# A change to a kernel

A Trainium2 kernel in Tile for eight cores. Each change is traced through the code before it is run; then its result is given, and at the end why.

## The inputs

From the reference program:

~~~python
kernel_name = 'mk_xattn_ffn_d2_seqx_r4_66ac8f'
~~~

The reference program's inputs, by name, type and shape, before any split over the cores:

~~~text
x: bfloat16 [2, 1024, 256]
ctx_1024: bfloat16 [2, 64, 256]
L0_xattn_W_q: bfloat16 [256, 256]
L0_xattn_W_k: bfloat16 [256, 256]
L0_xattn_W_v: bfloat16 [256, 256]
L0_xattn_W_fc: bfloat16 [256, 256]
L0_ffn_gate_w: bfloat16 [8, 256]
L0_ffn_experts_gate_up: bfloat16 [8, 704, 256]
L0_ffn_experts_down: bfloat16 [8, 256, 352]
L0_ffn_shared_gate_w: bfloat16 [704, 256]
L0_ffn_shared_up_w: bfloat16 [704, 256]
L0_ffn_shared_down_w: bfloat16 [256, 704]
L0_ffn_shared_expert_gate_w: bfloat16 [1, 256]
L1_xattn_Wq: bfloat16 [256, 256]
L1_xattn_bq: bfloat16 [256]
L1_xattn_Wk: bfloat16 [256, 256]
L1_xattn_bk: bfloat16 [256]
L1_xattn_Wv: bfloat16 [256, 256]
L1_xattn_bv: bfloat16 [256]
L1_xattn_Wo: bfloat16 [256, 256]
L1_xattn_bo: bfloat16 [256]
L1_ffn_Wr: bfloat16 [8, 256]
L1_ffn_A: bfloat16 [8, 64, 256]
L1_ffn_Bw: bfloat16 [8, 256, 64]
~~~

## The kernel

This version passes the check below.

~~~python
from concourse import mybir
import concourse.bass as bass
from concourse.masks import make_identity
from concourse.replica_groups import CoreAddress, get_dma_mask_from_physical, logical_to_physical_core_id
AF = mybir.ActivationFunctionType
OP = mybir.AluOpType
BF = mybir.dt.bfloat16
F32 = mybir.dt.float32
AX = mybir.AxisListType
ET = mybir.EngineType
D = 256
E = 8
NI = 704
LNEXP = "natural_log_exp_and_others"
def input_shard_spec():
    return {
        "x": ("core_a", ("core_b", "hbm"), None),
        "ctx_1024": ("core_a", None, None),
    }
def kernel(tc, ins, outs):
    nc = tc.nc
    with (
        tc.sbuf_pool(name="w", bufs=1) as W,
        tc.sbuf_pool(name="t", bufs=2) as T,
        tc.psum_pool(name="big", bufs=5) as PB,
        tc.psum_pool(name="sm", bufs=2) as PS,
        tc.psum_pool(name="acc", bufs=1) as PA,
        tc.manual_schedule(engines={ET.PE, ET.Activation, ET.DVE, ET.Pool, ET.SP}),
    ):
        Kern(tc, ins, outs, W, T, PB, PS, PA).run()
class Kern:
    def __init__(self, tc, ins, outs, W, T, PB, PS, PA):
        self.tc, self.nc, self.ins, self.out = tc, tc.nc, ins, outs[0]
        self.W, self.T, self.PB, self.PS, self.PA = W, T, PB, PS, PA
    def sm(self, shape, dt=F32):
        return self.PS.tile(shape, dt, name="sm", tag="sm")
    def big(self, shape, dt=F32):
        return self.PB.tile(shape, dt, name="big", tag="b")
    def loads(self):
        nc, W, ins = self.nc, self.W, self.ins
        act, sp, pool, dve = nc.scalar, nc.sync, nc.gpsimd, nc.vector
        self.x0 = [W.tile([128, D], BF, name=f"x0_{t}") for t in range(2)]
        for t in range(2):
            act.dma_start(out=self.x0[t][:], in_=ins["x"][0, 128 * t:128 * t + 128, :])
        act.preload_act_table_set(LNEXP)
        self.ctxT = W.tile([128, 2, 64], BF, name="ctxT")
        sp.dma_start_transpose(out=self.ctxT[:], in_=ins["ctx_1024"][0])
        def wT(name, key):
            t = W.tile([128, 2, 256], BF, name=name)
            sp.dma_start_transpose(out=t[:], in_=ins[key][:, :])
            return t
        self.wk0 = wT("wk0", "L0_xattn_W_k")
        self.wq0 = wT("wq0", "L0_xattn_W_q")
        self.wv0 = wT("wv0", "L0_xattn_W_v")
        self.wo0 = wT("wo0", "L0_xattn_W_fc")
        self.warm = W.tile([128, 512], BF, name="warm")
        dve.memset(self.warm[:], 0.0)
        self.eps = W.tile([128, 1], F32, name="eps")
        dve.memset(self.eps[:], 1e-5)
        self.ident = W.tile([128, 128], BF, name="ident")
        make_identity(nc, self.ident[:])
        self.identf = W.tile([128, 128], F32, name="identf")
        make_identity(nc, self.identf[:])
        bsel = W.tile([128, 8, 2], F32, name="bsel")
        dve.memset(bsel[:], 0.0)
        dve.memset(bsel[0:1, 0:4, 0:1], 1.0)
        dve.memset(bsel[0:1, 4:8, 1:2], 1.0)
        self.e0 = W.tile([128, 2, 128], F32, name="e0")
        dve.tensor_copy(self.e0[:].unsqueeze(1), bsel[:, bass.ds(self.pid, 1), :].unsqueeze(3).broadcast_to([128, 1, 2, 128]))
        hm = W.tile([128, 8], BF, name="hmask")
        pool.memset(hm[:], 0.25)
        pool.affine_select(out=hm[:], in_=hm[:], compare_op=OP.is_ge, fill=0.0, base=0, pattern=[[-16, 8]], channel_multiplier=1)
        pool.affine_select(out=hm[:], in_=hm[:], compare_op=OP.is_ge, fill=0.0, base=15, pattern=[[16, 8]], channel_multiplier=-1)
        self.hm = hm
        self.mask2 = W.tile([128, 2], F32, name="mask2")
        dve.reduce_sum(self.mask2[:], hm[:].rearrange("p (j a) -> p a j", a=2), AX.X)
        self.sel4 = W.tile([128, 4], BF, name="sel4")
        dve.reduce_max(self.sel4[:], hm[:].rearrange("p (j a) -> p j a", a=2), AX.X)
        self.ones4 = W.tile([4, 1], BF, name="ones4")
        dve.memset(self.ones4[:], 1.0)
        self.vbd = []
        for l in range(2):
            vbd = W.tile([128, 8, 34], BF, name=f"vbd{l}")
            pool.memset(vbd[:], 0.0)
            pool.memset(vbd[0:64, :, 32:33], 1.0)
            pool.memset(vbd[64:128, :, 33:34], 1.0)
            self.vbd.append(vbd)
        gw = W.tile([9, 256], BF, name="gw")
        pool.dma_start(out=gw[0:8, :], in_=ins["L0_ffn_gate_w"][:, :])
        pool.dma_start(out=gw[8:9, :], in_=ins["L0_ffn_shared_expert_gate_w"][:, :])
        self.gw = gw
        self.loads1(True)
        self.sele = W.tile([128, 9 * 128], BF, name="sele")
        pool.memset(self.sele[:], 1.0)
        pool.affine_select(out=self.sele[:], in_=self.sele[:], compare_op=OP.is_ge, fill=0.0, base=0, pattern=[[1, 9 * 128]], channel_multiplier=-128)
        pool.affine_select(out=self.sele[:], in_=self.sele[:], compare_op=OP.is_ge, fill=0.0, base=127, pattern=[[-1, 9 * 128]], channel_multiplier=128)
        self.wTt = W.tile([128, 256], BF, name="wTt")
        dve.memset(self.wTt[:], 0.0)
        self.guT = W.tile([128, 2, E * NI], BF, name="guT")
        self.guP = W.tile([128, 2, 2, 4, 128], BF, name="guP")
        self.guQ = W.tile([128, 2, 2, 2, 128], BF, name="guQ")
        self.sgT = W.tile([128, 2, NI], BF, name="sgT")
        self.suT = W.tile([128, 2, NI], BF, name="suT")
        self.edT = [W.tile([128, 2, 512], BF, name=f"edT{i}") for i in range(4)]
        self.edL = W.tile([128, 8, 256], BF, name="edL")
        self.edR = W.tile([128, 2, 256], BF, name="edR")
        self.sdT = W.tile([128, 5, 256], BF, name="sdT")
        self.sdL = W.tile([128, 1, 256], BF, name="sdL")
        gu_flat = ins["L0_ffn_experts_gate_up"].rearrange("e i f -> (e i) f")
        ed_flat = ins["L0_ffn_experts_down"].rearrange("e h i -> (e h) i")
        def gu(e, n):
            sp.dma_start_transpose(out=self.guT[:, :, e * NI:(e + n) * NI], in_=gu_flat[e * NI:(e + n) * NI, :])
        def ed(i):
            sp.dma_start_transpose(out=self.edT[i][:], in_=ed_flat[i * 512:(i + 1) * 512, 0:256])
        def edl(i):
            out = self.edL[:, 4 * i:4 * i + 4].rearrange("p e h -> p (e h)").unsqueeze(1)
            sp.dma_start_transpose(out=out, in_=ed_flat[i * 1024:(i + 1) * 1024, 224:352])
        gu(0, 1), gu(1, 1), gu(2, 2), gu(4, 2), ed(0), gu(6, 2), ed(1), ed(2)
        sp.dma_start_transpose(out=self.sgT[:], in_=ins["L0_ffn_shared_gate_w"][:, :])
        sp.dma_start_transpose(out=self.suT[:], in_=ins["L0_ffn_shared_up_w"][:, :])
        ed(3), edl(0), edl(1)
        sp.dma_start_transpose(out=self.sdT[:], in_=ins["L0_ffn_shared_down_w"][:, 0:640])
        sp.dma_start_transpose(out=self.sdL[:], in_=ins["L0_ffn_shared_down_w"][:, 576:704])
    def loads1(self, first=False):
        nc, W, ins = self.nc, self.W, self.ins
        pool = nc.gpsimd
        def ld(name, shape, src):
            t = W.tile(shape, BF, name=name)
            pool.dma_start(out=t[:], in_=src)
            return t
        def wN(name, key):
            return ld(name, [128, 2, 256], ins[key][:, :].rearrange("(c p) o -> p c o", p=128))
        if first:
            self.wk1 = wN("wk1", "L1_xattn_Wk")
            self.wq1 = wN("wq1", "L1_xattn_Wq")
            self.bq = ld("bq", [128, 2], ins["L1_xattn_bq"][:].rearrange("(c p) -> p c", p=128))
            self.wv1 = wN("wv1", "L1_xattn_Wv")
            self.bv = ld("bv", [128, 256], ins["L1_xattn_bv"][:].partition_broadcast(128))
            return
        self.wo1 = wN("wo1", "L1_xattn_Wo")
        self.bo = ld("bo", [128, 256], ins["L1_xattn_bo"][:].partition_broadcast(128))
        self.wr = ld("wr", [8, 256], ins["L1_ffn_Wr"][:, :])
        self.An = ld("An", [128, 4, 256], ins["L1_ffn_A"].rearrange("(c e) r f -> (e r) c f", e=2))
        self.Bn = W.tile([128, 2, E, 64], BF, name="Bn")
        for c in range(2):
            pool.dma_start(out=self.Bn[:, c], in_=ins["L1_ffn_Bw"].rearrange("e (c p) r -> c p e r", p=128)[c])
        self.every = [W.tile([128, 7, 256], BF, name=f"every{t}") for t in range(2)]
        self.y = [W.tile([128, D], BF, name=f"y{t}") for t in range(2)]
        for t in range(2):
            pool.memset(self.every[t][:], 0.0)
        self.cen = W.tile([128, 2, 256], BF, name="cen")
        pool.memset(self.cen[:], -1.0 / D)
        for c in range(2):
            pool.affine_select(out=self.cen[:, c], in_=self.cen[:, c], compare_op=OP.not_equal, fill=1.0 - 1.0 / D, base=128 * c, pattern=[[-1, 256]], channel_multiplier=1)
    def warmup(self, n):
        p = self.PA.tile([128, 512], F32, name="wrm", tag="acc")
        for _ in range(n):
            self.nc.tensor.matmul(p[:], self.warm[:, 0:128], self.warm[:], start=True, stop=True)
    def ctx_prep(self):
        dve, W = self.nc.vector, self.W
        ctxT = self.ctxT
        cm = W.tile([128, 2], F32, name="cm")
        dve.reduce_sum(cm[:], ctxT[:], AX.X)
        self.ctxc = W.tile([128, 2, 64], BF, name="ctxc")
        dve.scalar_tensor_tensor(self.ctxc[:], cm[:].unsqueeze(2).broadcast_to([128, 2, 64]), -1.0 / 64, ctxT[:], OP.mult, OP.add)
        self.ctxT2 = W.tile([128, 2, 2, 64], BF, name="ctxT2")
        dve.tensor_copy(self.ctxT2[:], ctxT[:].unsqueeze(2).broadcast_to([128, 2, 2, 64]))
    def ctx_k(self, l, wk):
        pe, dve = self.nc.tensor, self.nc.vector
        kp = self.sm([128, 2, 64])
        for c in range(2):
            for f in range(2):
                pe.matmul(kp[:, c], wk[:, f, 128 * c:128 * c + 128], self.ctxc[:, f, :], start=f == 0, stop=f == 1)
        kb = self.W.tile([128, 2, 2, 64], BF, name=f"kb{l}")
        dve.tensor_tensor(
            kb[:],
            kp[:].unsqueeze(2).broadcast_to([128, 2, 2, 64]),
            self.mask2[:].unsqueeze(1).unsqueeze(3).broadcast_to([128, 2, 2, 64]),
            OP.mult,
        )
        return kb
    def ctx_v(self, l, wv, bv):
        pe, dve, act = self.nc.tensor, self.nc.vector, self.nc.scalar
        vbd = self.vbd[l]
        vp = self.sm([128, 256])
        for f in range(2):
            pe.matmul(vp[:], self.ctxT2[:, f].rearrange("p a k -> p (a k)"), wv[:, f, :], start=f == 0, stop=f == 1)
        vv = vp[:].rearrange("p (t d) -> p t d", d=32)
        for a in range(2):
            r, cs = slice(64 * a, 64 * a + 64), slice(16 * a, 16 * a + 16)
            if bv is None:
                dve.tensor_copy(vbd[r, :, cs], vv[r, :, cs])
            else:
                bb = bv[:].rearrange("p (t d) -> p t d", d=32)
                dve.tensor_tensor(vbd[r, :, cs], vv[r, :, cs], bb[r, :, cs], OP.add)
        return vbd
    def ln_dve(self, S, x, again=False):
        dve, T = self.nc.vector, self.T
        S["x"] = x
        st = T.tile([128, 6], F32, name="st")
        if not again:
            S["mv"] = T.tile([128, 2], F32, name="mv")
        dve.bn_stats(st[:], x)
        dve.bn_aggr(S["mv"][:], st[:])
    def ln_act(self, S, again=False):
        act, T = self.nc.scalar, self.T
        ls = T.tile([128, 1], F32, name="ls")
        if not again:
            S["rs"] = T.tile([128, 1], F32, name="rs", bufs=4)
        rs = S["rs"]
        act.activation(ls[:], S["mv"][:, 1:2], AF.Ln, bias=self.eps[:])
        act.activation(rs[:], ls[:], AF.Exp, scale=-0.5)
    def ln_apply(self, S, name):
        xl = S["xl"] = self.T.tile([128, D], BF, name=name)
        self.nc.vector.tensor_scalar(xl[:], S["x"], S["mv"][:, 0:1], S["rs"][:], OP.subtract, OP.mult)
    def transpose2(self, x, name, eng):
        p = self.sm([128, 2, 128], BF)
        for c in range(2):
            self.nc.tensor.transpose(p[:, c], x[:, 128 * c:128 * c + 128], self.ident[:])
        o = self.T.tile([128, 2, 128], BF, name=name)
        eng(o[:], p[:])
        return o
    def at_q(self, S, wq, bq, ps=None):
        pe = self.nc.tensor
        qp = (ps or self.sm)([128, 2, 128])
        for c in range(2):
            for f in range(2):
                pe.matmul(qp[:, c], wq[:, f, 128 * c:128 * c + 128], S["xT"][:, f], start=f == 0, stop=f == 1)
        q = S["q"] = self.T.tile([128, 2, 128], BF, name="q")
        if bq is None:
            self.nc.vector.tensor_copy(q[:], qp[:])
        else:
            self.nc.vector.tensor_tensor(q[:], qp[:], bq[:].unsqueeze(2).broadcast_to([128, 2, 128]), OP.add)
    def at_s(self, S, kb, lo=0, hi=4):
        pe, act = self.nc.tensor, self.nc.scalar
        if lo == 0:
            S["pT"] = self.T.tile([128, 4, 2, 128], BF, name="pT")
        pT = S["pT"]
        for j in range(lo, hi):
            r = slice(32 * j, 32 * j + 32)
            sT = self.big([128, 2, 128])
            for c in range(2):
                pe.matmul(sT[:, c], kb[r, c].rearrange("p a k -> p (a k)"), S["q"][r, c], start=True, stop=True)
            act.activation(pT[:, j], sT[:], AF.Exp)
    def bound_a(self, l, wq, bq):
        pe, dve, W = self.nc.tensor, self.nc.vector, self.W
        gp = self.gp = self.big([128, 2, 128])
        for c in range(2):
            for f in range(2):
                w = wq[:, f, 128 * c:128 * c + 128]
                pe.matmul(gp[:, c], w, w, start=f == 0, stop=f == 1)
        self.bsel = None
        if bq is not None:
            self.bsel = W.tile([128, 2, 4], BF, name=f"bsel{l}")
            dve.tensor_tensor(self.bsel[:], self.sel4[:].unsqueeze(1).broadcast_to([128, 2, 4]), bq[:].unsqueeze(2).broadcast_to([128, 2, 4]), OP.mult)
    def bound_a2(self, l):
        gm = self.gm = self.W.tile([128, 2, 128], BF, name=f"gm{l}")
        self.nc.vector.tensor_tensor(
            gm[:].rearrange("p c (h d) -> p c h d", d=16),
            self.gp[:].rearrange("p c (h d) -> p c h d", d=16),
            self.hm[:].unsqueeze(1).unsqueeze(3).broadcast_to([128, 2, 8, 16]),
            OP.mult,
        )
    def bound_b(self, l, kb):
        vp = self.vp = self.big([128, 2, 128])
        for c in range(2):
            self.nc.tensor.matmul(vp[:, c], self.gm[:, c], kb[:, c].rearrange("p a k -> p (a k)"), start=True, stop=True)
    def bound_b2(self, l, kb):
        self.pr = self.W.tile([128, 2, 128], BF, name=f"pr{l}")
        self.nc.vector.tensor_tensor(self.pr[:], self.vp[:], kb[:].rearrange("p c a k -> p c (a k)"), OP.mult)
    def bound_c(self, l, kb):
        pe = self.nc.tensor
        n = 1 if self.bsel is None else 2
        qd = self.qd = (self.big if l == 0 else self.sm)([4, n, 256])
        pe.matmul(qd[:, 0], self.sel4[:], self.pr[:].rearrange("p c k -> p (c k)"), start=True, stop=True)
        if n == 2:
            for c in range(2):
                pe.matmul(qd[:, 1, 128 * c:128 * c + 128], self.bsel[:, c], kb[:, c].rearrange("p a k -> p (a k)"), start=True, stop=True)
    def bound_c2(self, l):
        dve, W, qd = self.nc.vector, self.W, self.qd
        mx = W.tile([4, 2], F32, name=f"mx{l}")
        dve.reduce_max(mx[:, 0:1], qd[:, 0], AX.X)
        if self.bsel is not None:
            b2 = W.tile([4, 256], F32, name=f"b2{l}")
            self.nc.scalar.activation(b2[:], qd[:, 1], AF.Square)
            dve.reduce_max(mx[:, 1:2], b2[:], AX.X)
            dve.scalar_tensor_tensor(mx[:, 0:1], mx[:, 1:2], 32.0 / 8352.0, mx[:, 0:1], OP.mult, OP.add)
        self.over = W.tile([4, 1], BF, name=f"over{l}")
        dve.tensor_scalar(self.over[:], mx[:, 0:1], 6400.0 / 8352.0, None, OP.is_gt)
    def bound_d(self, l):
        cnt = (self.big if l == 0 else self.sm)([1, 1])
        self.nc.tensor.matmul(cnt[:], self.over[:], self.ones4[:], start=True, stop=True)
        self.fl = self.W.tile([1, 1], mybir.dt.int32, name=f"fl{l}")
        self.nc.vector.tensor_copy(self.fl[:], cnt[:])
    def load_flag(self):
        return self.nc.values_load(self.fl[0:1, 0:1], engines=[ET.PE, ET.Activation, ET.DVE], min_val=0, max_val=4)
    def at_safe(self, S, kb, vbd):
        pe, dve, act, T = self.nc.tensor, self.nc.vector, self.nc.scalar, self.T
        sps = [self.big([128, 2, 128]) for _ in range(2)]
        pp = self.big([128, 2, 128], BF)
        for j in range(4):
            r = slice(32 * j, 32 * j + 32)
            sp_ = sps[j % 2]
            for c in range(2):
                pe.matmul(sp_[:, c], S["q"][r, c], kb[r, c].rearrange("p a k -> p (a k)"), start=True, stop=True)
            heads = sp_[:].rearrange("p c (a k) -> p (c a) k", a=2)
            m = T.tile([128, 4], F32, name="msafe", bufs=1)
            dve.reduce_max(m[:], heads, AX.X)
            d = T.tile([128, 4, 64], F32, name="dsafe", bufs=1)
            dve.tensor_tensor(d[:], heads, m[:].unsqueeze(2).broadcast_to([128, 4, 64]), OP.subtract)
            P = T.tile([128, 2, 128], BF, name="Psafe", bufs=1)
            act.activation(P[:].rearrange("p c k -> p (c k)"), d[:].rearrange("p h k -> p (h k)"), AF.Exp)
            for c in range(2):
                pe.transpose(pp[:, c], P[:, c], self.ident[:])
            dve.tensor_copy(S["pT"][:, j], pp[:])
        o = S["o"]
        self.at_v(S, vbd, o)
    def at_v(self, S, vbd, o=None):
        self.at_v_mm(S, vbd)
        self.at_v_n(S, o)
    def at_v_mm(self, S, vbd):
        pe = self.nc.tensor
        np_ = S["np"] = self.sm([128, 8, 34])
        for j in range(4):
            for c in range(2):
                pe.matmul(np_[:, 4 * c + j], S["pT"][:, j, c], vbd[:, 4 * c + j], start=True, stop=True)
    def at_v_n(self, S, o=None):
        dve, np_ = self.nc.vector, S["np"]
        rc = self.T.tile([128, 8, 2], F32, name="rc")
        dve.reciprocal(rc[:], np_[:, :, 32:34])
        if o is None:
            o = S["o"] = self.T.tile([128, D], BF, name="o")
        dve.tensor_tensor(
            o[:].rearrange("p (t a d) -> p t a d", a=2, d=16),
            np_[:, :, 0:32].rearrange("p t (a d) -> p t a d", d=16),
            rc[:].unsqueeze(3).broadcast_to([128, 8, 2, 16]),
            OP.mult,
        )
    def at_o(self, S, wo, res, name, dt=F32, x=None):
        pe, dve = self.nc.tensor, self.nc.vector
        fp = self.sm([128, D])
        for c in range(2):
            pe.matmul(fp[:], S["oT"][:, c], wo[:, c], start=c == 0, stop=c == 1)
        if x is None:
            x = self.W.tile([128, D], dt, name=name)
        dve.tensor_tensor(x[:], fp[:], res, OP.add)
        return x
    def router_prep(self):
        act, W = self.nc.scalar, self.W
        gs = W.tile([9, 1], F32, name="gs")
        gcp = W.tile([9, 256], BF, name="gcp")
        act.activation(gcp[:], self.gw[:], AF.Copy, scale=-1.0 / D, accum_out=gs[:])
        self.gc = W.tile([9, 256], F32, name="gc")
        act.activation(self.gc[:], self.gw[:], AF.Identity, bias=gs[:])
    def router_prep2(self):
        pe, act, W, gc = self.nc.tensor, self.nc.scalar, self.W, self.gc
        gp = self.big([128, 2, 16])
        for c in range(2):
            pe.transpose(gp[:, c, 0:9], gc[:, 128 * c:128 * c + 128], self.identf[0:9, 0:9])
        self.gT = W.tile([128, 2, 9], F32, name="gT")
        act.copy(self.gT[:], gp[:, :, 0:9])
    def router_t(self, S):
        p = self.sm([128, 2, 128])
        for c in range(2):
            self.nc.tensor.transpose(p[:, c], S["x1"][:, 128 * c:128 * c + 128], self.identf[:])
        S["x1Tp"] = p
    def router_tc(self, S, again=False):
        if not again:
            S["x1T"] = self.T.tile([128, 2, 128], F32, name="x1T")
        self.nc.scalar.copy(S["x1T"][:], S["x1Tp"][:])
    def router_mm(self, S, t):
        for f in range(2):
            self.nc.tensor.matmul(self.lp[:, t, 0:9], S["x1T"][:, f], self.gT[:, f], start=f == 0, stop=f == 1)
    def router_w(self, A, B):
        dve, act, T = self.nc.vector, self.nc.scalar, self.T
        lg = self.lg = T.tile([128, 2, 9], F32, name="lg")
        for t, S in ((0, A), (1, B)):
            dve.tensor_scalar(lg[:, t], self.lp[:, t, 0:9], S["rs"][:], None, OP.mult)
        m8 = T.tile([128, 2, 8], F32, name="m8")
        for t in range(2):
            dve.max(m8[:, t], lg[:, t, 0:8])
        d = T.tile([128, 2, 9], F32, name="dl")
        dve.tensor_copy(d[:, :, 8:9], lg[:, :, 8:9])
        dve.tensor_tensor(d[:, :, 0:8], lg[:, :, 0:8], m8[:, :, 0:1].broadcast_to([128, 2, 8]), OP.subtract)
        th = self.th = T.tile([128, 2, 9], F32, name="th")
        act.activation(th[:], d[:], AF.Tanh, scale=0.5)
        self.msk = T.tile([128, 2, 8], F32, name="msk")
        dve.tensor_tensor(self.msk[:], lg[:, :, 0:8], m8[:, :, 1:2].broadcast_to([128, 2, 8]), OP.is_ge)
    def router_w2(self, step):
        dve, T = self.nc.vector, self.T
        if step == 1:
            dve.tensor_tensor(self.w9[:, :, 0:8], self.e2[:], self.rc[:].unsqueeze(2).broadcast_to([128, 2, 8]), OP.mult)
            return
        th = self.th
        w9 = self.w9 = T.tile([128, 2, 9], BF, name="w9")
        a = T.tile([128, 2, 8], F32, name="ra")
        dve.tensor_scalar(a[:], th[:, :, 0:8], -1.0, 1.0, OP.mult, OP.add)
        dve.tensor_scalar(w9[:, :, 8:9], th[:, :, 8:9], 0.5, 0.5, OP.mult, OP.add)
        r = T.tile([128, 2, 8], F32, name="rr")
        dve.reciprocal(r[:], a[:])
        ex = T.tile([128, 2, 8], F32, name="ex")
        dve.scalar_tensor_tensor(ex[:], th[:, :, 0:8], 1.0, r[:], OP.add, OP.mult)
        sm = T.tile([128, 2], F32, name="smx")
        dve.reduce_sum(sm[:], ex[:], AX.X)
        e2 = T.tile([128, 2, 8], F32, name="e2")
        dve.tensor_tensor(e2[:], ex[:], self.msk[:], OP.mult)
        rc = T.tile([128, 2], F32, name="rcx")
        dve.reciprocal(rc[:], sm[:])
        self.e2, self.rc = e2, rc
    def router_b(self, k):
        pe, act = self.nc.tensor, self.nc.scalar
        if k == -1:
            wp = self.sm([9, 2, 128], BF)
            for t in range(2):
                pe.transpose(wp[:, t], self.w9[:, t], self.ident[:])
            act.copy(self.wTt[0:9], wp[:].rearrange("p t n -> p (t n)"))
            self.wB = self.W.tile([128, 9, 2, 128], BF, name="wB")
            return
        n = 1 if k == 4 else 2
        bp = self.sm([128, 2, 256])
        for j in range(n):
            e = 2 * k + j
            pe.matmul(bp[:, j], self.sele[:, 128 * e:128 * e + 128], self.wTt[:], start=True, stop=True)
        act.copy(self.wB[:, 2 * k:2 * k + n].rearrange("p e t n -> p e (t n)"), bp[:, 0:n])
    def gu(self, S, g):
        self.gu_mm(S, g)
        self.gu_h(S, g)
    def gu_w(self, u, j, f, up):
        if u < 4:
            o = (2 * u + j // 2) * NI + up * 352 + 128 * (j % 2)
            return self.guT[:, f, o:o + 128]
        if u == 4:
            return self.guP[:, f, up, j]
        if u == 5 and j < 2:
            return self.guQ[:, f, up, j]
        o = [0, 128, 256, 384, 512, 576][j - 2 if u == 5 else j + 2]
        return (self.suT if up else self.sgT)[:, f, o:o + 128]
    def gu_rest(self, n, k, eng):
        w = 128 // n
        out = (self.guP if n == 2 else self.guQ)[:, :, :, k].rearrange("p f u (e i) -> p f u e i", i=w)
        src = self.guT[:].rearrange("p f (e u i) -> p f u e i", e=E, u=2)[:, :, :, n * k:n * k + n, 288 if n == 2 else 256:352 if n == 2 else 288]
        eng.tensor_copy(out, src)
    def gu_mm(self, S, u):
        pe, act, T = self.nc.tensor, self.nc.scalar, self.T
        gps, ups = self.big([128, 4, 128]), self.big([128, 4, 128])
        for dst, up in ((gps, 0), (ups, 1)):
            for j in range(4):
                for f in range(2):
                    pe.matmul(dst[:, j], self.gu_w(u, j, f, up), S["x2T"][:, f], start=f == 0, stop=f == 1)
        sg = T.tile([128, 4, 128], BF, name="sg", bufs=4)
        act.activation(sg[:], gps[:], AF.Silu)
        S["gu", u] = sg, ups
    def gu_h(self, S, u):
        sg, ups = S.pop(("gu", u))
        hu = self.T.tile([128, 4, 128], BF, name="hu", bufs=8)
        self.nc.vector.tensor_tensor(hu[:], sg[:], ups[:], OP.mult)
        S["hu", u] = hu
    def hw(self, S, u, eng):
        t, hT = S["t"], S["hT"]
        hu = S.pop(("hu", u))
        if u < 4:
            eng.tensor_tensor(
                hT[:, 4 * u:4 * u + 4].rearrange("p (e j) n -> p e j n", j=2),
                hu[:].rearrange("p (e j) n -> p e j n", j=2),
                self.wB[:, 2 * u:2 * u + 2, t].unsqueeze(2).broadcast_to([128, 2, 2, 128]),
                OP.mult,
            )
        elif u == 4:
            eng.tensor_tensor(hT[:, 16:20], hu[:], self.wX[:, 0:4, t], OP.mult)
        else:
            lo = 0
            if u == 5:
                eng.tensor_tensor(hT[:, 20:22], hu[:, 0:2], self.wX[:, 4:6, t], OP.mult)
                lo = 2
            eng.tensor_tensor(hT[:, 4 * u + lo:4 * u + 4], hu[:, lo:4], self.wB[:, 8:9, t].broadcast_to([128, 4 - lo, 128]), OP.mult)
    def mixed_gates(self, n, eng):
        if n == 2:
            self.wX = self.W.tile([128, 6, 2, 128], BF, name="wX")
        w = 128 // n
        for b in range(n):
            r = slice(w * b, w * b + w)
            eng.tensor_copy(self.wX[r, 0:4] if n == 2 else self.wX[r, 4:6], self.wB[r, b:8:n])
    def ed_quads(self, g, eng):
        for b in (1, 3, 0, 2):
            eng.tensor_copy(self.edR[32 * b:32 * b + 32, g], self.edL[32:64, 4 * g + b])
    def ed_pairs(self, g, eng):
        eng.tensor_copy(self.edL[0:64, 4 * g + 1:4 * g + 4:2], self.edL[64:128, 4 * g:4 * g + 4:2])
    def down(self, S, lo, hi):
        for i in range(lo, hi):
            lh = S["hT"][:, i]
            if i < 16:
                e, j = divmod(i, 2)
                rhs = self.edT[e // 2][:, j, 256 * (e % 2):256 * (e % 2) + 256]
            elif i < 20:
                rhs = self.edL[:, 2 * (i - 16) + 1]
            elif i < 22:
                rhs = self.edR[:, i - 20]
            elif i < 27:
                rhs = self.sdT[:, i - 22]
            else:
                rhs, lh = self.sdL[64:128, 0], S["hT"][64:128, i]
            self.nc.tensor.matmul(S["acc"][:], lh, rhs, start=i == 0, stop=i == 27)
    def l1_prep(self, step):
        pe, dve, act, pool, W = self.nc.tensor, self.nc.vector, self.nc.scalar, self.nc.gpsimd, self.W
        if step == 0:
            self.kb1 = self.ctx_k(1, self.wk1)
            self.ctx_v(1, self.wv1, self.bv)
        elif step in (1, 2):
            if step == 1:
                self.BT = W.tile([128, 4, 256], BF, name="BT")
            bp = self.big([128, 2, 256], BF)
            for c in range(2):
                for j in range(2):
                    e = 4 * (step - 1) + 2 * j
                    pe.transpose(bp[:, j, 128 * c:128 * c + 128], self.Bn[:, c, e:e + 2].rearrange("p e r -> p (e r)"), self.ident[:])
            act.copy(self.BT[:, 2 * step - 2:2 * step], bp[:])
        elif step == 30:
            self.sA = W.tile([128, 4], F32, name="sA")
            self.scr = W.tile([128, 256], BF, name="scr")
            for j in range(2):
                act.activation(self.scr[:], self.An[:, j], AF.Copy, accum_out=self.sA[:, j:j + 1])
        elif step == 31:
            sA, scr = self.sA, self.scr
            for j in range(2, 4):
                act.activation(scr[:], self.An[:, j], AF.Copy, accum_out=sA[:, j:j + 1])
            self.sw = W.tile([8, 1], F32, name="sw")
            act.activation(scr[0:8], self.wr[:], AF.Copy, accum_out=self.sw[:])
        elif step == 32:
            sA, sw = self.sA, self.sw
            self.Ac = W.tile([128, 4, 256], BF, name="Ac")
            nA = W.tile([128, 4], F32, name="nA")
            pool.tensor_scalar(nA[:], sA[:], -1.0 / D, None, OP.mult)
            pool.tensor_tensor(self.Ac[:], self.An[:], nA[:].unsqueeze(2).broadcast_to([128, 4, 256]), OP.add)
            nw = W.tile([8, 1], F32, name="nw")
            pool.tensor_scalar(nw[:], sw[:], -1.0 / D, None, OP.mult)
            self.wrc = W.tile([8, 256], F32, name="wrc")
            pool.tensor_tensor(self.wrc[:], self.wr[:], nw[:].broadcast_to([8, 256]), OP.add)
        elif step == 4:
            rp = self.sm([128, 2, 8])
            for c in range(2):
                pe.transpose(rp[:, c], self.wrc[:, 128 * c:128 * c + 128], self.identf[0:8, 0:8])
            self.wrT = W.tile([128, 2, 8], BF, name="wrT")
            act.copy(self.wrT[:], rp[:])
    def run(self):
        nc, tc, W, T = self.nc, self.tc, self.W, self.T
        pe, dve, act, pool, sp = nc.tensor, nc.vector, nc.scalar, nc.gpsimd, nc.sync
        self.pid = dve.partition_id()
        A, B = {"t": 0}, {"t": 1}
        TT = ((0, A), (1, B))
        self.loads()
        self.warmup(6)
        for t, S in TT:
            self.ln_dve(S, self.x0[t][:])
            self.ln_act(S)
        self.ctx_prep()
        for t, S in TT:
            self.ln_apply(S, "xl")
        A["xT"] = self.transpose2(A["xl"], "xT", act.copy)
        kb0 = self.ctx_k(0, self.wk0)
        B["xT"] = self.transpose2(B["xl"], "xT", act.copy)
        self.bound_a(0, self.wq0, None)
        self.at_q(A, self.wq0, None)
        self.bound_a2(0)
        self.at_q(B, self.wq0, None)
        self.router_prep()
        self.at_s(A, kb0)
        self.ctx_v(0, self.wv0, None)
        self.bound_b(0, kb0)
        self.bound_b2(0, kb0)
        self.at_s(B, kb0)
        self.at_v(A, self.vbd[0])
        self.at_v_mm(B, self.vbd[0])
        self.bound_c(0, kb0)
        self.at_v_n(B)
        self.bound_c2(0)
        A["oT"] = self.transpose2(A["o"], "oT", act.copy)
        self.router_prep2()
        A["x1"] = self.at_o(A, self.wo0, self.x0[0][:], "x1_0")
        self.kb1 = self.ctx_k(1, self.wk1)
        B["oT"] = self.transpose2(B["o"], "oT", act.copy)
        self.bound_d(0)
        self.bound_a(1, self.wq1, self.bq)
        self.bound_a2(1)
        B["x1"] = self.at_o(B, self.wo0, self.x0[1][:], "x1_1")
        flag0 = self.load_flag()
        with tc.If(flag0 != 0):
            for t, S in TT:
                self.at_safe(S, kb0, self.vbd[0])
                S["oT"] = self.transpose2(S["o"], "oT", act.copy)
                self.at_o(S, self.wo0, self.x0[t][:], None, x=S["x1"])
        for t, S in TT:
            self.router_t(S)
            self.ln_dve(S, S["x1"][:])
        self.lp = self.sm([128, 2, 16])
        for t, S in TT:
            self.router_tc(S)
            self.ln_act(S)
        act.preload_act_table_set("silu_and_others")
        self.bound_b(1, self.kb1)
        self.bound_b2(1, self.kb1)
        for t, S in TT:
            self.ln_apply(S, "xl")
        for t, S in TT:
            self.router_mm(S, t)
            S["x2T"] = self.transpose2(S["xl"], f"x2T{t}", dve.tensor_copy)
            S["hT"] = W.tile([128, 28, 128], BF, name=f"hT{t}")
        self.router_w(A, B)
        self.gu_mm(A, 0)
        self.gu_mm(B, 0)
        self.gu_h(A, 0)
        self.router_w2(0)
        self.router_w2(1)
        self.gu_h(B, 0)
        self.gu(A, 1)
        self.router_b(-1)
        self.loads1()
        self.gu_rest(2, 0, pool)
        self.gu_rest(2, 1, pool)
        self.gu_rest(4, 0, pool)
        self.gu_rest(2, 2, pool)
        self.gu_rest(2, 3, pool)
        self.gu_rest(4, 1, pool)
        self.gu(B, 1)
        self.router_b(0)
        self.hw(A, 0, dve)
        A["acc"] = self.PA.tile([128, D], F32, name="accA", tag="acc")
        self.gu(A, 2)
        self.router_b(1)
        self.hw(B, 0, dve)
        self.hw(A, 1, dve)
        self.gu(B, 2)
        self.router_b(2)
        self.router_b(3)
        self.hw(B, 1, pool)
        self.down(A, 0, 4)
        self.gu(A, 3)
        self.router_b(4)
        self.ctx_v(1, self.wv1, self.bv)
        self.hw(A, 2, dve)
        self.down(A, 4, 8)
        self.gu(B, 3)
        self.hw(B, 2, pool)
        self.mixed_gates(2, dve)
        self.mixed_gates(4, pool)
        self.l1_prep(30)
        self.gu(A, 4)
        self.bound_c(1, self.kb1)
        self.hw(A, 3, dve)
        self.bound_c2(1)
        self.down(A, 8, 12)
        self.gu(B, 4)
        self.hw(B, 3, pool)
        self.l1_prep(31)
        self.ed_quads(0, pool)
        self.gu(A, 5)
        self.hw(A, 4, dve)
        self.down(A, 12, 16)
        self.ed_quads(1, pool)
        self.ed_pairs(0, dve)
        self.ed_pairs(1, dve)
        self.gu(B, 5)
        self.bound_d(1)
        self.hw(B, 4, pool)
        self.hw(A, 5, dve)
        self.gu(A, 6)
        self.hw(A, 6, dve)
        self.down(A, 16, 20)
        self.gu(B, 6)
        act.preload_act_table_set(LNEXP)
        self.hw(B, 5, pool)
        self.down(A, 20, 28)
        self.l1_prep(32)
        B["acc"] = self.big([128, D])
        def x2(S):
            x = S["x2"] = T.tile([128, D], F32, name="x2")
            dve.tensor_tensor(x[:], S["acc"][:], S["x1"][:], OP.add)
            xb = S["x2b"] = T.tile([128, D], F32, name="x2b")
            pool.tensor_tensor(xb[:], x[:], self.bo[:], OP.add)
        def weights_T(c):
            p = self.big([128, 4, 128], BF)
            for j in range(4):
                pe.transpose(p[:, j], self.Ac[:, j, 128 * c:128 * c + 128], self.ident[:])
            act.copy(self.AcT[:, c], p[:])
        self.AcT = W.tile([128, 2, 4, 128], BF, name="AcT")
        x2(A)
        self.ln_dve(A, A["x2"][:])
        self.ln_act(A)
        flag1 = self.load_flag()
        self.hw(B, 6, dve)
        self.ln_apply(A, "xl")
        self.down(B, 0, 16)
        A["xT"] = self.transpose2(A["xl"], "xT", act.copy)
        self.down(B, 16, 19)
        self.at_q(A, self.wq1, self.bq)
        self.down(B, 19, 23)
        self.at_s(A, self.kb1)
        self.down(B, 23, 28)
        x2(B)
        self.warmup(1)
        self.ln_dve(B, B["x2"][:])
        self.at_v(A, self.vbd[1])
        self.ln_act(B)
        self.l1_prep(4)
        weights_T(0)
        self.warmup(2)
        with tc.If(flag1 != 0):
            self.at_safe(A, self.kb1, self.vbd[1])
        self.ln_apply(B, "xl")
        A["oT"] = self.transpose2(A["o"], "oT", dve.tensor_copy)
        B["xT"] = self.transpose2(B["xl"], "xT", act.copy)
        A["x3"] = self.at_o(A, self.wo1, A["x2b"][:], "x3_0", BF)
        weights_T(1)
        self.warmup(1)
        self.ln_dve(A, A["x3"][:])
        A["x3T"] = self.transpose2(A["x3"], "x3T0", act.copy)
        self.ln_act(A)
        self.warmup(2)
        lp = self.sm([128, 8])
        for f in range(2):
            pe.matmul(lp[:], A["x3T"][:, f], self.wrT[:, f], start=f == 0, stop=f == 1)
        m8 = T.tile([128, 8], F32, name="m81")
        dve.max(m8[:], lp[:])
        dl = T.tile([128, 8], F32, name="dl1")
        dve.tensor_scalar(dl[:], lp[:], m8[:, 0:1], None, OP.subtract)
        mk = T.tile([128, 8], F32, name="mk1")
        dve.tensor_scalar(mk[:], lp[:], m8[:, 1:2], None, OP.is_ge)
        ex = T.tile([128, 8], F32, name="ex1")
        act.activation(ex[:], dl[:], AF.Exp, scale=A["rs"][:])
        self.l1_prep(1)
        self.at_q(B, self.wq1, self.bq, self.big)
        self.at_s(B, self.kb1)
        G = W.tile([128, 9], F32, name="G")
        Gall = W.tile([128, 8, 9], F32, name="Gall")
        dve.scalar_tensor_tensor(G[:, 0:8], ex[:], 1.0, mk[:], OP.mult, OP.mult, accum_out=G[:, 8:9])
        with tc.collective(replica_groups=[list(range(8))], shared_outs=[Gall[:]], sems=1) as cc:
            (recv,) = cc.sems
            cc.remote_dma_broadcast_einops(Gall[:], G[:], remote_sem=recv, repeat="R p f -> S p R f")
            cc.wait_inc(recv, 16, acquire=[Gall[:]])
        def mid_mm(S):
            p = S["midp"] = self.big([128, 4, 128])
            for j in range(4):
                for f in range(2):
                    pe.matmul(p[:, j], self.AcT[:, f, j], S["x3T"][:, f], start=f == 0, stop=f == 1)
            mid = S["mid"] = W.tile([128, 4, 128], BF, name=f"mid{S['t']}")
            act.copy(mid[:], p[:])
        mid_mm(A)
        self.l1_prep(2)
        self.at_v(B, self.vbd[1])
        self.warmup(3)
        gcol = self.big([128, 9])
        for i in range(2):
            pe.matmul(gcol[:], self.e0[:, i], Gall[:, 4 * i], start=i == 0, stop=i == 1)
        with tc.If(flag1 != 0):
            self.at_safe(B, self.kb1, self.vbd[1])
        B["oT"] = self.transpose2(B["o"], "oT", act.copy)
        self.warmup(1)
        B["x3"] = self.W.tile([128, D], BF, name="x3_1")
        gcs = W.tile([128, 4], F32, name="gcs")
        rg = T.tile([128, 1], F32, name="rg")
        dve.reciprocal(rg[:], gcol[:, 8:9])
        for a in range(2):
            r = slice(64 * a, 64 * a + 64)
            dve.tensor_scalar(gcs[r], gcol[r, a:8:2], rg[r], None, OP.mult)
        gB = W.tile([128, 4, 256], BF, name="gB")
        for j in range(4):
            if j < 3:
                dve.tensor_scalar(gB[:, j], self.BT[:, j], gcs[:, j:j + 1], None, OP.mult)
            else:
                act.mul(gB[:, j], self.BT[:, j], gcs[:, j:j + 1])
        self.at_o(B, self.wo1, B["x2b"][:], None, x=B["x3"])
        every, y = self.every, self.y
        yp = [self.big([128, D]) for t in range(2)]
        def y_mm(S, rhs, first):
            for f in range(2):
                pe.matmul(yp[S["t"]][:], S["x3T"][:, f], rhs[:, f], start=first and f == 0, stop=not first and f == 1)
        def y_out(S):
            dve.scalar_tensor_tensor(y[S["t"]][:], yp[S["t"]][:], S["rs"][:], S["x3"][:], OP.mult, OP.add)
        y_mm(A, self.cen, True)
        self.warmup(1)
        for j in range(4):
            pe.matmul(yp[0][:], A["mid"][:, j], gB[:, j], start=False, stop=j == 3)
        y_out(A)
        weff = W.tile([128, 2, 256], BF, name="weff")
        wp_ = [self.big([128, 256]) for c in range(2)]
        for c in range(2):
            for j in range(4):
                pe.matmul(wp_[c][:], self.Ac[:, j, 128 * c:128 * c + 128], gB[:, j], start=j == 0, stop=j == 3)
            if c == 0:
                B["x3T"] = self.transpose2(B["x3"], "x3T1", act.copy)
        self.ln_dve(B, B["x3"][:])
        act.copy(weff[:, 0], wp_[0][:])
        self.ln_act(B)
        dve.tensor_copy(weff[:, 1], wp_[1][:])
        y_mm(B, self.cen, True)
        y_mm(B, weff, False)
        y_out(B)
        of = self.out[:, :, :].rearrange("b n d -> (b n) d").rearrange("(r t p) d -> p r t d", t=2, p=128)
        with tc.collective(replica_groups=[list(range(8))], shared_outs=[e[:] for e in every], sems=2) as cc:
            for arm in tc.SwitchCoreId([ET.Pool]):
                rank = arm.logical % 8
                base = arm.logical - rank
                node = arm.node_id_4
                phys = [logical_to_physical_core_id(base + r, node) for r in range(8)]
                mask = [get_dma_mask_from_physical(phys[r], phys[0]) for r in range(8)]
                home = CoreAddress.from_physical(phys[0])
                if rank:
                    for t in range(2):
                        cc.remote_dma(
                            every[t][:, rank - 1],
                            y[t][:],
                            remote_sem=cc.sems[t],
                            pid=home.pnc,
                            routing_id=home.rid,
                            dma_engine_mask=mask[rank],
                        )
                else:
                    cc.wait_entry_barrier(synchronizes=[e[:] for e in every])
                    for t in range(2):
                        cc.wait_inc(cc.sems[t], sum(m.bit_count() for m in mask[1:]), acquire=[every[t][:]])
        for t in range(2):
            sp.dma_start(out=of[:, 0, t], in_=y[t][:])
            sp.dma_start(out=of[:, 1:, t], in_=every[t][:])
~~~

## The check

Each version is built for the chip and then run in the instruction-level simulator with its race detector on. The run must end, and the outputs must be finite and agree with the reference within bounds. A version can fail by a data race, a semaphore race, a deadlock, NaN or inf, wrong values, a read of memory that it has not written, or a refusal by the build. The simulator fills memory that was never written with NaN and refuses most reads of bytes that still belong to an earlier tile. Tile gives a tile its slot at its first write; tiles of one tag take their slots in the order in which the code first writes them, while other ready work may be reordered; a deadlock over slots is found when the kernel is built.

## Change 1, to the kernel above

~~~diff
--- before.py
+++ after.py
@@ -279,12 +279,13 @@
     def bound_c2(self, l):
         dve, W, qd = self.nc.vector, self.W, self.qd
         mx = W.tile([4, 2], F32, name=f"mx{l}")
-        dve.reduce_max(mx[:, 0:1], qd[:, 0], AX.X)
-        if self.bsel is not None:
-            b2 = W.tile([4, 256], F32, name=f"b2{l}")
-            self.nc.scalar.activation(b2[:], qd[:, 1], AF.Square)
-            dve.reduce_max(mx[:, 1:2], b2[:], AX.X)
-            dve.scalar_tensor_tensor(mx[:, 0:1], mx[:, 1:2], 32.0 / 8352.0, mx[:, 0:1], OP.mult, OP.add)
+        if self.bsel is None:
+            dve.reduce_max(mx[:, 0:1], qd[:, 0], AX.X)
+        else:
+            b2 = W.tile([4, 1], F32, name=f"b2{l}")
+            dve.tensor_reduce(mx[:], qd[:], AX.X, OP.max, apply_absolute_value=True)
+            dve.tensor_tensor(b2[:], mx[:, 1:2], mx[:, 1:2], OP.mult)
+            dve.scalar_tensor_tensor(mx[:, 0:1], b2[:], 32.0 / 8352.0, mx[:, 0:1], OP.mult, OP.add)
         self.over = W.tile([4, 1], BF, name=f"over{l}")
         dve.tensor_scalar(self.over[:], mx[:, 0:1], 6400.0 / 8352.0, None, OP.is_gt)
     def bound_d(self, l):
@@ -517,12 +518,11 @@
         elif step == 30:
             self.sA = W.tile([128, 4], F32, name="sA")
             self.scr = W.tile([128, 256], BF, name="scr")
-            for j in range(2):
-                act.activation(self.scr[:], self.An[:, j], AF.Copy, accum_out=self.sA[:, j:j + 1])
+        elif 33 <= step < 37:
+            j = step - 33
+            act.activation(self.scr[:], self.An[:, j], AF.Copy, accum_out=self.sA[:, j:j + 1])
         elif step == 31:
-            sA, scr = self.sA, self.scr
-            for j in range(2, 4):
-                act.activation(scr[:], self.An[:, j], AF.Copy, accum_out=sA[:, j:j + 1])
+            scr = self.scr
             self.sw = W.tile([8, 1], F32, name="sw")
             act.activation(scr[0:8], self.wr[:], AF.Copy, accum_out=self.sw[:])
         elif step == 32:
@@ -579,8 +579,6 @@
         self.kb1 = self.ctx_k(1, self.wk1)
         B["oT"] = self.transpose2(B["o"], "oT", act.copy)
         self.bound_d(0)
-        self.bound_a(1, self.wq1, self.bq)
-        self.bound_a2(1)
         B["x1"] = self.at_o(B, self.wo0, self.x0[1][:], "x1_1")
         flag0 = self.load_flag()
         with tc.If(flag0 != 0):
@@ -596,13 +594,16 @@
             self.router_tc(S)
             self.ln_act(S)
         act.preload_act_table_set("silu_and_others")
-        self.bound_b(1, self.kb1)
-        self.bound_b2(1, self.kb1)
-        for t, S in TT:
-            self.ln_apply(S, "xl")
+        self.bound_a(1, self.wq1, self.bq)
+        self.ln_apply(A, "xl")
+        self.bound_a2(1)
+        self.ln_apply(B, "xl")
         for t, S in TT:
             self.router_mm(S, t)
             S["x2T"] = self.transpose2(S["xl"], f"x2T{t}", dve.tensor_copy)
+            if t == 0:
+                self.bound_b(1, self.kb1)
+                self.bound_b2(1, self.kb1)
             S["hT"] = W.tile([128, 28, 128], BF, name=f"hT{t}")
         self.router_w(A, B)
         self.gu_mm(A, 0)
@@ -633,24 +634,29 @@
         self.router_b(3)
         self.hw(B, 1, pool)
         self.down(A, 0, 4)
+        self.l1_prep(30)
         self.gu(A, 3)
         self.router_b(4)
+        self.bound_c(1, self.kb1)
+        self.l1_prep(33)
+        self.hw(A, 2, dve)
+        self.bound_c2(1)
+        self.down(A, 4, 8)
         self.ctx_v(1, self.wv1, self.bv)
-        self.hw(A, 2, dve)
-        self.down(A, 4, 8)
         self.gu(B, 3)
+        self.l1_prep(34)
         self.hw(B, 2, pool)
         self.mixed_gates(2, dve)
         self.mixed_gates(4, pool)
-        self.l1_prep(30)
+        self.bound_d(1)
         self.gu(A, 4)
-        self.bound_c(1, self.kb1)
+        self.l1_prep(35)
         self.hw(A, 3, dve)
-        self.bound_c2(1)
         self.down(A, 8, 12)
         self.gu(B, 4)
+        self.l1_prep(36)
+        self.l1_prep(31)
         self.hw(B, 3, pool)
-        self.l1_prep(31)
         self.ed_quads(0, pool)
         self.gu(A, 5)
         self.hw(A, 4, dve)
@@ -659,7 +665,6 @@
         self.ed_pairs(0, dve)
         self.ed_pairs(1, dve)
         self.gu(B, 5)
-        self.bound_d(1)
         self.hw(B, 4, pool)
         self.hw(A, 5, dve)
         self.gu(A, 6)
~~~

### Trace

1. The hunks, in order.
 - `bound_c2`: for layer 0 the plain `reduce_max` stays. For layer 1 one `tensor_reduce` of `qd` [4,2,256] goes into `mx` [4,2], then a square in `b2`, now [4,1]. The ScalarE `Square` goes.
 - `l1_prep`: step 30 only makes `sA` and `scr`. Steps 33 to 36 each write one column of `sA`. Step 31 keeps only `sw`.
 - `run`: `bound_a(1)` and `bound_a2(1)` leave the place before `flag0` and go after the table preload, interleaved with `ln_apply`. `bound_b(1)` and `bound_b2(1)` go into the `t == 0` pass of the router loop. These use tag `b`.
 - `bound_c(1)` and `bound_c2(1)` move before `down(A, 4, 8)`, and `ctx_v(1)` after it. `bound_d(1)` moves before `gu(A, 4)`. These use tag `sm`. Steps 30, 33 to 36 and 31 are spread over the FFN.

2. The new reduce. `bound_c` with n = 2 writes `qd[:, 0]` (256 columns) and `qd[:, 1, 0:128]` and `qd[:, 1, 128:256]`. Is any of the 512 columns unwritten? No: 256 + 128 + 128 = 512 fp32, exactly one 2 KiB bank. Each later matmul has `start=True` in the same bank and quadrant. The Trainium skill's PSUM page says that this clears bits and not data, and no group accumulates across these matmuls, so earlier columns survive.

3. Shape and engine of the reduce. Input [4,2,256] reduced over X gives [4,2], the shape of `mx[:]`. `ctx_prep` reduces [128,2,64] to [128,2] in the same form. It runs on VectorE with one PSUM input and fp32 output in SBUF, which the PSUM page allows. The argument order (out, in, axis, op) agrees with `reduce_max(out, in, axis)` extended by an op. The definition of `tensor_reduce` and its keyword `apply_absolute_value` is not printed, so a small chance of a refusal remains.

4. Values. Is max|q| squared the same as the max of q squared? Yes, up to fp32 rounding. Column 0 now also takes an absolute value. `qd[:, 0]` sums kᵀGk over blocks of G = W·Wᵀ, nonnegative apart from rounding, so the absolute maximum is essentially the old maximum. At worst it raises the bound, and the flag then selects `at_safe`, an equivalent softmax. `b2` is written before `scalar_tensor_tensor` reads it, and `mx[:, 0:1]` in place is elementwise on one column. Operands all start at partition 0, so the two-quadrant hazard does not arise. The same-engine dependencies between these small DVE ops need waits by the VectorE page; they are tile accesses, for which Tile emits the semaphores.

5. `sA`. Step 33 writes column 0, 34 column 1, 35 column 2, 36 column 3. The calls are after `router_b(4)`, after `gu(B, 3)`, after `gu(A, 4)` and after `gu(B, 4)`. `l1_prep(30)` comes before `gu(A, 3)`, so `self.sA` and `self.scr` exist at step 33. All four columns are written before `l1_prep(32)` reads `sA[:]` on Pool. The chain of `elif`s catches 31 and 32 correctly, since `33 <= step < 37` excludes them. `sw` is still written by step 31, before 32.

6. Can the earlier read of `An` stall ScalarE for ever? `An` is loaded in `loads1()` on the Pool queue, issued after `router_b(-1)` and before the `gu_rest` copies. Pool work ahead of it is memsets, selects and earlier DMAs, none of which waits for step 33. ScalarE may stall for the load, but the load completes without it. `scr` is rewritten by ScalarE only.

7. `bound_a(1)` after the `If`. It reads `wq1`, `bq`, `sel4`, all created in `loads`. It sets `self.bsel` to the layer-1 tile; `bound_c(0)` and `bound_c2(0)` ran long before, when it was None. `self.gp` from layer 0 was consumed by `bound_a2(0)`. `flag0` is read from `fl0` before `bound_d(1)` rebinds `self.fl`.

8. PE and DVE order there, under the manual schedule. PE: `gp` matmuls, router A, transpose A, `vp` matmuls, router B, transpose B. DVE: `bsel`, apply A, `gm`, apply B, copy `x2T0`, `pr`, copy `x2T1`. Transpose A needs apply A; `vp` needs `gm`, which is before `x2T0` in DVE order and needs only `gp`; `pr` needs `vp`; transpose B needs apply B. Every edge goes forward, so there is no cycle.

9. Tag `b`, five slots, around it. `gp` is released by `bound_a2` and `vp` by `bound_b2`. Next come `gps`/`ups` for A and B, four tiles. Does a fifth need, or a late release of `vp`, close a cycle? Both `gp` and `vp` are released in DVE order before `router_w`, and their producers precede `gu_mm` on PE. `gps` is freed by the Silu. No closed wait forms.

10. Tag `sm`, two slots, around the router. The two `x1Tp` tiles are freed by the `router_tc` copies. Then `lp` holds one slot from `router_mm(A)` to `router_w`, while transposes A and B share the other. Transpose B waits for the `x2T0` copy, which stands before `pr` on DVE. The inserted `vp` uses the other tag, so this tag's order is unchanged here.

11. Tag `sm` in the FFN. New order: `bp` for k = 4, `qd`, `vp` of `ctx_v(1)`, `cnt`. `qd` needs the slot of `bp` for k = 3, freed by a ScalarE copy. `vp` needs the slot of `bp` for k = 4, whose copy is ahead of step 33 on ScalarE. `cnt` needs the slot of `qd`, freed by the reduce. DVE runs `gu_h(A,3)`, `hw(A,2)`, the reduce chain, the `vbd` adds, `gu_h(B,3)`, `mixed_gates(2)`, the copy to `fl1`. PE runs `bound_c`, `down(A,4,8)`, `ctx_v`, `gu_mm(B,3)`, `bound_d`, `gu_mm(A,4)`. `down(A,4,8)` needs `hw(A,1)`, already ahead of `hw(A,2)` on DVE. `bound_d` needs `over`, which precedes the adds. All forward.

12. Dependencies of the moved consumers. `pr` is written by `bound_b2(1)` in the router loop, before `bound_c(1)`. `vbd[1]` is still written well before `at_v(A, self.vbd[1])`. `fl1` is written before the second `load_flag()`, which stays in place. `mixed_gates` on DVE reads `wB` for experts 0 to 7, copied by ScalarE ahead of that point. `b2` shrinks, so SBUF does not grow.

13. Activation tables. With Silu active the moved ScalarE work is `Copy` only, which the ScalarE page lists as a filler in every set. The removed `Square` takes its dependence on ScalarE away from `bound_c2(1)`.

14. Weighing. No fault is certain or probable. The riskiest new access is the whole-bank read of `qd`, closed by the 256 + 128 + 128 columns written in `bound_c`; the only open point is the unprinted signature of `tensor_reduce`. The forecast is a pass.

Verdict before the run: it passes the check (chance of passing: 90 in 100).

### Result

The version passed the check.

## Why change 1 passed

A near version deadlocked:

~~~text
concourse.bass_interp.DeadlockException: Deadlock detected!
Tile big_421 (needed by I-420, BassTileConditionalBlock from kernel.py::585) is waiting for a slot of tag 'b' of pool 'big' (bufs=5); only 1 of that tag's slots is held (by big_401), but this control-flow block can't start until as many are free as its body uses.
If the tiles on a line above must be live at the same time, raise bufs= for their tag or give some of them another tag.
Core 0, ins I-558, InstMatmult from kernel.py::366 deadlocked waiting for instruction I-488, InstTensorTensor from kernel.py::347 to complete in instruction I-558
[cut]
~~~

From that version to this one:

~~~diff
--- before.py
+++ after.py
@@ -581,5 +581,4 @@
         self.bound_d(0)
         B["x1"] = self.at_o(B, self.wo0, self.x0[1][:], "x1_1")
-        self.bound_a(1, self.wq1, self.bq)
         flag0 = self.load_flag()
         with tc.If(flag0 != 0):
@@ -591,5 +590,4 @@
             self.router_t(S)
             self.ln_dve(S, S["x1"][:])
-        self.bound_a2(1)
         self.lp = self.sm([128, 2, 16])
         for t, S in TT:
@@ -597,11 +595,14 @@
             self.ln_act(S)
         act.preload_act_table_set("silu_and_others")
-        self.bound_b(1, self.kb1)
+        self.bound_a(1, self.wq1, self.bq)
         self.ln_apply(A, "xl")
-        self.bound_b2(1, self.kb1)
+        self.bound_a2(1)
         self.ln_apply(B, "xl")
         for t, S in TT:
             self.router_mm(S, t)
             S["x2T"] = self.transpose2(S["xl"], f"x2T{t}", dve.tensor_copy)
+            if t == 0:
+                self.bound_b(1, self.kb1)
+                self.bound_b2(1, self.kb1)
             S["hT"] = W.tile([128, 28, 128], BF, name=f"hT{t}")
         self.router_w(A, B)
~~~

The likeliest place to break was the tag `b` pool (bufs=5) around `tc.If(flag0 != 0)`. Its body calls `at_safe` for A and for B, and each call takes three `big` tiles: two `sps` and one `pp`. That is six tiles on five slots, so one held slot is enough to keep the block from starting.

In the near version `self.bound_a(1, self.wq1, self.bq)` stands before `flag0 = self.load_flag()`, while its reader `self.bound_a2(1)` comes after the block. So the `gp` tile is live across the conditional. The message gives the rule: the block "can't start until as many are free as its body uses". One slot was held, by `big_401`. That is this `gp`, since every other `b` tile written before the block has its reader before the block. The reader that would free it is queued behind the block, so neither can proceed. The last line of the message is a consequence. Counted in the printed code, line 366 is the transpose in `router_t`, which follows the block, and line 347 is the add in `at_o`; I-488 is numbered after the block's I-420, so it is likely the add inside the block, which never starts.

In the passing version `bound_a(1)` and `bound_a2(1)` both stand after the block, with only `self.ln_apply(A, "xl")` between them. Layer 0's `qd` and `cnt`, also tag `b`, are read by `bound_c2(0)` and `bound_d(0)` before it. No `b` tile is left live at the `If`. The original kernel kept both calls before the block, which protected it equally.

`bound_b(1)` and `bound_b2(1)` stand after the block in both versions, so they do not decide the case.

On a chip. No chip run of this version is shown, and a pass in the simulator leaves that open.

The trace in hindsight. The forecast was right, but the deciding fact was never stated: no `b` tile may stay live across `tc.If(flag0 != 0)`. Step 7 places `bound_a(1)` after the `If` and checks names only; step 8's forward order and step 9's "`gp` is released by `bound_a2`" give the ingredients, without counting the conditional's slots. Step 9 starts its slot count after the block.

Step 3 left `tensor_reduce`'s signature open, as its definition is not printed; the pass settles that the build accepts `apply_absolute_value=True`. Step 2's count, 256 + 128 + 128 = 512, is right.

To carry over. When a change moves a pool tile's producer or its last reader across a `tc.If`, check whether the tile stays live over the block, since before it starts the block needs free slots of that tag for the tiles its body first writes, at most `bufs` of them.
